# A change to a kernel

A Trainium2 kernel in Tile. Each change is traced through the code before it is run; then its result is given, and at the end why.

## The inputs

From the reference program:

~~~python
kernel_name = 'mk_seq_preln_d2_jaxref_r8_1abd85'
~~~

The reference program's inputs, by name, type and shape:

~~~text
L0_attn_z: float32 [2, 1024, 128]
L0_attn_wq: float32 [128, 64]
L0_attn_wk: float32 [128, 64]
L0_attn_wv: float32 [128, 64]
L0_attn_fcq_w: float32 [64, 1024]
L0_attn_fcq_b: float32 [1024]
L0_attn_fck_w: float32 [64, 1024]
L0_attn_fck_b: float32 [1024]
L0_attn_fcv_w: float32 [64, 1024]
L0_attn_fcv_b: float32 [1024]
L0_attn_fco_w: float32 [1024, 128]
L0_attn_fco_b: float32 [128]
L0_ffn_router_w: float32 [8, 128]
L0_ffn_up_proj: float32 [8, 128, 256]
L0_ffn_down_proj: float32 [8, 128, 128]
L1_attn_W_kv_down: float32 [128, 128]
L1_attn_W_k_up: float32 [128, 128]
L1_attn_W_v_up: float32 [128, 128]
L1_attn_W_q: float32 [128, 128]
L1_attn_W_q_rope: float32 [128, 32]
L1_attn_W_k_rope: float32 [128, 32]
L1_attn_W_o: float32 [128, 128]
L1_ffn_Wr1: float32 [128, 32]
L1_ffn_br1: float32 [32]
L1_ffn_Wr2: float32 [32, 8]
L1_ffn_br2: float32 [8]
L1_ffn_Ws1: float32 [128, 512]
L1_ffn_bs1: float32 [512]
L1_ffn_Ws2: float32 [512, 128]
L1_ffn_bs2: float32 [128]
L1_ffn_We1: float32 [8, 128, 512]
L1_ffn_be1: float32 [8, 512]
L1_ffn_We2: float32 [8, 512, 128]
L1_ffn_be2: float32 [8, 128]
~~~

## The kernel

This version passes the check below. Parts that the changes do not touch are left out, as marked.

~~~python
import math
from contextlib import ExitStack
import concourse.bass as bass
import concourse.tile as tile
from concourse import mybir
from concourse.bass_types import dram_disjoint_views
from concourse._compat import with_exitstack
from concourse.masks import make_identity
F32 = mybir.dt.float32
I32 = mybir.dt.int32
U32 = mybir.dt.uint32
AF = mybir.ActivationFunctionType
ALU = mybir.AluOpType
AX = mybir.AxisListType
ET = mybir.EngineType
P = 128
C = 128
NB = 2
T = 1024
NT = T // P
QB = 512
NQB = T // QB
TPB = QB // P
# ... lines 24 to 26 left out
H1, D1, DR = 16, 8, 32
NE = 8
NI = 4
def sorted_tiles(nt):
    return (2 * nt * 128 - NE) // 128 + NE
NS = sorted_tiles(NT)
def bc(ap, shape):
    return ap.to_broadcast(list(shape))
@with_exitstack
def two_layers(ctx, tc, a, out):
    nc = tc.nc
    const = ctx.enter_context(tc.tile_pool(name="const", bufs=1))
    psum = {}
    def enter_psum(stack, ns, nt, na):
        for k, bufs in (("s", ns), ("t", nt), ("a", na)):
            psum[k] = stack.enter_context(tc.tile_pool(name=f"ps{k}", bufs=bufs, space=bass.MemoryType.PSUM))
    small = ctx.enter_context(tc.tile_pool(name="small", bufs=4))
    def wide():
        return psum["s"].tile([P, 2 * QB], F32, tag="s", name="ps_s")
    def bank():
        return psum["t"].tile([P, QB], F32, tag="t", name="ps_t")
    def acc_bank():
        return psum["a"].tile([P, QB], F32, tag="a", name="ps_a")
# ... lines 50 to 54 left out
    xs = []
    for b in range(NB):
# ... lines 57 to 60 left out
        xs.append(xb)
    ident = const.tile([P, P], F32, tag="ident", name="ident")
    make_identity(nc, ident)
# ... lines 64 to 70 left out
    f0w = late0.enter_context(tc.tile_pool(name="f0w", bufs=1, side="right"))
    enter_psum(ctx, 2, 3, 1)
    def root(r, v, gap=1):
        n = r.shape[1]
        w, z = [small.tile([P, NT], F32, tag=f"rt{k}", name=f"rt{k}", bufs=1)[:, :n] for k in range(2)]
        nc.vector.tensor_scalar(w, v, EPS, None, ALU.add)
        nc.gpsimd.tensor_tensor(r, w, bc(neg_half, [P, n]), ALU.pow)
        for _ in range(gap):
            yield
        nc.vector.tensor_tensor(z, r, r, ALU.mult)
        nc.vector.tensor_tensor(z, z, w, ALU.mult)
        nc.vector.tensor_scalar(z, z, -0.5, 1.5, ALU.mult, ALU.add)
        nc.vector.tensor_tensor(r, r, z, ALU.mult)
    def shift(mv, rstd):
        nm = small.tile([P, NT], F32, tag="shift", name="shift", bufs=2)[:, :rstd.shape[1]]
        nc.vector.scalar_tensor_tensor(nm, mv[:, :, 0], -1.0, rstd, ALU.mult, ALU.mult)
        return nm
    def layernorm_steps(b, pool, got, bufs=2, tag="lnT", first=False, gap=1):
        xb = xs[b]
        stats = small.tile([P, NT, 6], F32, tag="bnst", name="bnst", bufs=2)
        mv = small.tile([P, NT, 2], F32, tag="bnmv", name="bnmv", bufs=2)
        for t in range(NT):
            nc.vector.bn_stats(stats[:, t, :], xb[:, t, :])
            nc.vector.bn_aggr(mv[:, t, :], stats[:, t, :])
            if t % 2 == 1:
                yield
        rstd = small.tile([P, NT], F32, tag="rstd", name="rstd", bufs=2)
        if first:
            nc.scalar.activation(rstd, mv[:, :, 1], AF.Sqrt, bias=eps_col)
            nc.vector.reciprocal(rstd, rstd)
        else:
            yield from root(rstd, mv[:, :, 1], gap)
            nm = shift(mv, rstd)
# ... lines 104 to 123 left out
    def picks(lg, nt, softmax_of_top, hots, gates):
# ... lines 125 to 130 left out
        mx, ssum, rs = t2("r_mx"), t2("r_sum"), t2("r_rs")
        nc.vector.tensor_reduce(mx[:, :, 0], lg, AX.X, ALU.max)
        nc.vector.tensor_tensor(lg, lg, bc(mx, shape), ALU.subtract)
# ... lines 134 to 136 left out
        nc.vector.tensor_reduce(ssum[:, :, 0], pr, AX.X, ALU.add)
        nc.vector.reciprocal(rs, ssum)
        nc.vector.tensor_tensor(pr, pr, bc(rs, shape), ALU.mult)
        def pick(values, tag, hot):
            m, r = t2(f"r_m{tag}"), t2(f"r_k{tag}")
            eq = t3("r_eq")
            nc.vector.tensor_reduce(m[:, :, 0], values, AX.X, ALU.max)
            nc.vector.tensor_tensor(eq, values, bc(m, shape), ALU.is_equal)
            nc.vector.tensor_tensor(eq, eq, rank, ALU.mult)
            nc.vector.tensor_reduce(r[:, :, 0], eq, AX.X, ALU.max)
            nc.vector.tensor_tensor(hot, eq, bc(r, shape), ALU.is_equal)
# ... lines 148 to 150 left out
        rest = t3("r_rest")
        nc.vector.scalar_tensor_tensor(rest, hots[0], -2.0, pr, ALU.mult, ALU.add)
        m2 = pick(rest, "2", hots[1])
# ... lines 154 to 156 left out
        if softmax_of_top:
            nc.vector.tensor_tensor(den, m2, m1, ALU.subtract)
            nc.scalar.activation(g2, den, AF.Exp, scale=0.5)
            nc.vector.tensor_scalar(den, g2, 1.0, None, ALU.add)
            nc.vector.reciprocal(g1, den)
            nc.vector.tensor_tensor(g2, g2, g1, ALU.mult)
        else:
            nc.vector.tensor_tensor(den, m1, m2, ALU.add)
            nc.vector.reciprocal(den, den)
            nc.vector.tensor_tensor(g1, m1, den, ALU.mult)
            nc.vector.tensor_tensor(g2, m2, den, ALU.mult)
    def gates0(b, got):
        ps = bank()
# ... lines 170 to 176 left out
        yield from picks(lg, NT, False, [hot1, hot2], [g1, g2])
        shape = [P, NT, NE]
        gate = small.tile(shape, F32, tag="gate0", name="gate0", bufs=NB)
        nc.vector.tensor_tensor(hot1, hot1, bc(g1, shape), ALU.mult)
        nc.vector.tensor_tensor(gate, hot2, bc(g2, shape), ALU.mult)
        nc.vector.tensor_tensor(gate, gate, hot1, ALU.add)
        got.append(gate)
    def route0(b, pool, tag, bufs, got, gap):
        yield from layernorm_steps(b, pool, got, bufs, tag, gap=gap)
        yield
        yield from gates0(b, got)
    def experts0(b, got, temp):
        units = [(n, e) for n in range(NQB) for e in range(NE)]
        begun = []
        def step(begin=True):
            lnT, gate = got
            fresh = int(begin and len(units) > 0)
            if fresh:
                n, e = units.pop(0)
                s = wide()
                for k in range(2):
                    nc.tensor.matmul(s[:, k * QB:(k + 1) * QB], up0[:, e, k * P:(k + 1) * P],
                                     lnT[:, n * QB:(n + 1) * QB], start=True, stop=True)
                h = temp[0]()
                nc.scalar.activation(h, s[:, :QB], AF.Silu)
                nc.vector.tensor_tensor(h, h, s[:, QB:], ALU.mult)
                begun.append((n, e, h))
            if len(begun) > fresh:
                n, e, h = begun.pop(0)
                ps = bank()
# ... lines 207 to 210 left out
                nc.vector.tensor_tensor(o, ps.rearrange("p (t c) -> p t c", c=C),
                                        bc(gate[:, n * TPB:(n + 1) * TPB, e:e + 1], [P, TPB, C]), ALU.mult)
                xv = xs[b][:, n * TPB:(n + 1) * TPB, :]
                nc.gpsimd.tensor_tensor(xv, xv, o, ALU.add)
            return len(units) + len(begun)
        return step
    def places(hots, got):
        nt = hots.shape[2]
        ns = sorted_tiles(nt)
        shape = [P, nt, NE]
        hot = small.tile([P, NT, NE], F32, tag="s_hot", name="s_hot", bufs=1)[:, :nt, :]
        nc.vector.tensor_tensor(hot, hots[:, 0], hots[:, 1], ALU.add)
        below = f1.tile([P, QB], F32, tag="r1", name="below")[:, :P]
        nc.vector.tensor_scalar(below, upper, 0.0, None, ALU.is_lt)
        yield
# ... lines 226 to 241 stand in the diff
        upto = small.tile([P, 1, NE], F32, tag="s_up", name="s_up", bufs=1)
        nc.vector.tensor_tensor(wide_e, bc(count, square), bc(steps128[:, :, :NE], square), ALU.is_gt)
        nc.vector.tensor_reduce(tiles, wide_e, AX.X, ALU.add)
        nc.vector.tensor_tensor(wide_e, bc(tiles.unsqueeze(1), square), before, ALU.mult)
        nc.vector.tensor_reduce(upto[:, 0, :], wide_e, AX.X, ALU.add)
        base = small.tile([P, 1, NE], F32, tag="s_bs", name="s_bs", bufs=1)
        nc.vector.tensor_tensor(base[:, 0, :], upto[:, 0, :], tiles, ALU.subtract)
        nc.vector.scalar_tensor_tensor(pos, bc(base, shape), float(P), pos, ALU.mult, ALU.add)
        yield
        rows = small.tile([P, 2 * NT], F32, tag="s_rw", name="s_rw", bufs=1)[:, :2 * nt].rearrange("p (k t) -> p k t", k=2)
        for k in range(2):
            nc.vector.tensor_tensor(hots[:, k], hots[:, k], pos, ALU.mult)
            nc.vector.tensor_reduce(rows[:, k], hots[:, k], AX.X, ALU.add)
        ge = small.tile([1, NS, NE], F32, tag="s_ge", name="s_ge", bufs=1)[:, :ns, :]
        ef = small.tile([1, NS], F32, tag="s_ef", name="s_ef", bufs=1)[:, :ns]
        ei = small.tile([1, NS], I32, tag="s_ei", name="s_ei", bufs=2)[:, :ns]
        nc.vector.tensor_tensor(ge, bc(nth[:, :ns].unsqueeze(2), [1, ns, NE]), bc(upto[:1], [1, ns, NE]), ALU.is_ge)
        nc.vector.tensor_reduce(ef, ge, AX.X, ALU.add)
        nc.vector.tensor_scalar(ei, ef, float(NE - 1), None, ALU.min)
        got += [rows, ei]
    def tokens_of(rows, gates, got):
        nt = rows.shape[2]
        ns = sorted_tiles(nt)
        n = 2 * nt
        rows = rows.rearrange("p k t -> p (k t)")
        ge = f1.tile([P, QB], F32, tag="r1", name="ge")[:, :n * (ns + 1)].rearrange("p (n s) -> p n s", n=n)
        nc.vector.tensor_tensor(ge, bc(rows.unsqueeze(2), [P, n, ns + 1]),
                                bc(steps128[:, :, :ns + 1], [P, n, ns + 1]), ALU.is_ge)
        low = small.tile([P, 2 * NT], F32, tag="s_lo", name="s_lo", bufs=1)[:, :n]
        nc.vector.tensor_reduce(low, ge[:, :, 1:], AX.X, ALU.add)
        nc.vector.scalar_tensor_tensor(low, low, -float(P), rows, ALU.mult, ALU.add)
        yield
        tile_hot = a1.tile([P, 2 * QB], F32, tag="hs", name="hot")[:, :2 * n * ns].rearrange("p (n o s) -> p n o s", n=n, o=2)
        nc.vector.tensor_tensor(tile_hot[:, :, 0, :], ge[:, :, :ns], ge[:, :, 1:], ALU.subtract)
        shape = [P, nt, ns]
        for k in range(2):
            th = tile_hot[:, k * nt:(k + 1) * nt]
            nc.vector.tensor_tensor(th[:, :, 1, :], th[:, :, 0, :], bc(gates[:, k].unsqueeze(2), shape), ALU.mult)
            nc.vector.tensor_tensor(th[:, :, 0, :], th[:, :, 0, :], bc(number[:, k, :nt].unsqueeze(2), shape), ALU.mult)
        yield
        place_hot = f1.tile([P, 2 * NT, P], F32, tag="place_hot", name="place_hot")
        for c in range(0, n, TPB):
            w = min(TPB, n - c)
            nc.vector.tensor_tensor(place_hot[:, c:c + w, :], bc(place.unsqueeze(1), [P, w, P]),
                                    bc(low[:, c:c + w].unsqueeze(2), [P, w, P]), ALU.is_equal)
# ... lines 287 to 294 stand in the diff
        idx = small.tile([P, NS], F32, tag="s_ix", name="s_ix", bufs=2)[:, :ns]
        nc.vector.scalar_tensor_tensor(idx, row, 0.0, nobody[:, :ns], ALU.is_equal, ALU.mult)
        to = small.tile([P, NS], U32, tag="s_to", name="s_to", bufs=NB)[:, :ns]
        nc.vector.scalar_tensor_tensor(to, row, -1.0, idx, ALU.add, ALU.add)
        idx = small.tile([P, NS], F32, tag="s_ix", name="s_ix", bufs=2)[:, :ns]
        nc.vector.tensor_scalar(idx, row, float(T), -float(T), ALU.is_gt, ALU.mult)
        nc.vector.scalar_tensor_tensor(idx, row, -1.0, idx, ALU.add, ALU.add)
        token = small.tile([P, NS], U32, tag="s_id", name="s_id", bufs=NB)[:, :ns]
        nc.vector.tensor_scalar(token, idx, 0.0, None, ALU.max)
        got += [token, to, gate]
    routed0 = {0: [], 1: []}
    with ExitStack() as st:
        w0 = st.enter_context(tc.tile_pool(name="w0", bufs=1))
        a0 = st.enter_context(tc.tile_pool(name="a0", bufs=1))
        dr = st.enter_context(tc.tile_pool(name="dr0", bufs=2, space=bass.MemoryType.DRAM))
        NP = H0 // 2
# ... lines 311 to 316 left out
        bias = {}
        for k in "qkv":
            bias[k] = load(w0, f"b{k}", [P, NP], a[f"fc{k}"][D0:D0 + 1, :].rearrange("o (j p) -> p (o j)", p=P),
# ... lines 320 to 323 left out
        before = const.tile([P, NE, NE], F32, tag="before", name="before")
# ... lines 325 to 329 left out
        nc.vector.tensor_tensor(before, bc(rank3[:, :1, :], [P, NE, NE]), rank3.rearrange("p e r -> p r e"), ALU.is_ge)
# ... lines 331 to 333 left out
        def latents(b):
            got = []
            yield from layernorm_steps(b, a0, got, first=(b == 0))
# ... lines 337 to 340 left out
            for n in range(NQB):
                yield
                cols = slice(n * QB, (n + 1) * QB)
                ps = bank()
# ... lines 345 to 347 left out
            ps = bank()
            for t in range(NT):
                nc.tensor.matmul(ps[:, t * D0:(t + 1) * D0], lnT[:, t * P:(t + 1) * P], wv, start=True, stop=True)
            nc.scalar.copy(zv.rearrange("p t d -> p (t d)"), ps)
        def output_weights():
            fcvT = w0.tile([P, NP, D0], F32, tag="fcvT", name="fcvT")
            ps = bank()
            for j in range(NP):
                nc.tensor.transpose(ps[:, j * D0:(j + 1) * D0], fcv[:, j * P:(j + 1) * P], ident[:D0, :D0])
            nc.vector.tensor_copy(fcvT.rearrange("p j d -> p (j d)"), ps)
            for n in range(2):
                yield
                ps = bank()
# ... lines 361 to 366 left out
                nc.scalar.copy(wout[:, n * NP // 2:(n + 1) * NP // 2, :], ps.rearrange("p (j c) -> p j c", c=C))
        def output_bias():
            ps = bank()
            for j in range(NP):
                nc.tensor.matmul(ps[:1, :C], bias["v"][:, j:j + 1], fco[:, j, :],
                                 start=(j == 0), stop=(j == NP - 1))
            row = w0.tile([1, C], F32, tag="obrow", name="obrow")
            nc.vector.tensor_tensor(row, ps[:1, :C], fco_b, ALU.add)
            ps = bank()
            nc.tensor.matmul(ps[:, :C], ones_row, row, start=True, stop=True)
            full = w0.tile([P, C], F32, tag="obias", name="obias")
            nc.vector.tensor_copy(full, ps[:, :C])
            return full
        pairs = {}
        def project_qk(b, pr, n):
# ... lines 382 to 385 left out
            z, cols = lat[b][0], slice(n * QB, (n + 1) * QB)
            got = []
            for h in range(2):
                ps = bank()
# ... lines 390 to 392 left out
            nc.vector.tensor_scalar(qk[:, 0, cols], got[0], bias["q"][:, pr:pr + 1], 1.0 / math.sqrt(D0),
                                    ALU.add, ALU.mult)
            nc.scalar.activation(qk[:, 1, cols], got[1], AF.Identity, bias=bias["k"][:, pr:pr + 1])
        units = [(b, pr, qt) for b in range(NB) for pr in range(NP) for qt in range(NT)]
        N = len(units)
        probs, probsT, sums, recips, accs, aoTs = {}, {}, {}, {}, {}, {}
# ... lines 399 to 412 left out
        def exponentials(i, s, nmx):
            b, pr, qt = units[i]
            if qt == 0:
                sums[b, pr] = small.tile([P, 2, NT], F32, tag="ssum0", name="ssum0", bufs=3)
# ... lines 417 to 422 left out
        def reciprocals(key):
            rs = small.tile([P, 2, NT], F32, tag="rs0", name="rs0", bufs=2)
            nc.vector.reciprocal(rs, sums.pop(key))
            return rs
        def scale(key, rs):
# ... lines 428 to 433 left out
            flat = dr.tile([2, T], F32, tag="flat", name="flat")
# ... lines 435 to 439 left out
        def fill(i, f):
            h, half = f // 2, f % 2
# ... lines 442 to 446 left out
        def evict(i, f, ps, copy):
            h, half = f // 2, f % 2
            copy(probsT[i][h][:, half * TPB:(half + 1) * TPB, :], ps.rearrange("p (j q) -> p j q", q=P))
        def values(i):
            b, pr, qt = units[i]
            key = b, pr, qt // TPB
# ... lines 453 to 475 left out
        with tc.manual_schedule(engines={ET.PE, ET.DVE, ET.Activation}):
# ... lines 477 to 483 left out
            routing = route0(0, f0w, "lnT", 1, routed0[0], 1)
            temp = [lambda: a0.tile([P, T], F32, tag="pT", name="h0", bufs=6)[:, :QB],
                    lambda: a0.tile([P, T], F32, tag="p", name="o0", bufs=4)[:, :QB]]
            experts = experts0(0, routed0[0], temp)
            for i in range(N + 3):
# ... lines 489 to 504 left out
                if done:
                    rs = reciprocals(done)
# ... lines 507 to 516 left out
                after = (b, pr + 1) if pr + 1 < NP else (b + 1, 0)
# ... lines 518 to 554 left out
    for o in range(2):
        rows, rot = slice(o * 64, o * 64 + 32), slice(o * 64 + 32, o * 64 + 64)
# ... lines 557 to 565 left out
    a1 = ctx.enter_context(tc.tile_pool(name="a1", bufs=1))
# ... lines 567 to 569 left out
    def prepare(b):
        got = []
        yield from layernorm_steps(b, a1, got, 1, gap=1 if b else 5)
# ... lines 573 to 581 left out
        def rotated(k, src, scale, keep, bufs):
            w = wqk1[k].rearrange("c m o d -> c m (o d)")
            keep[b] = o = [a1.tile([P, T], F32, tag=f"{k}{g}", name=f"{k}{g}", bufs=bufs) for g in range(2)]
            for n in range(NQB):
                cols = slice(n * QB, (n + 1) * QB)
                rot = a1.tile([P, QB], F32, tag="rot", name="rot", bufs=2)
                for m, dst, table in ((2, rot, sinT), (0, o[0][:, cols], cosT), (1, o[1][:, cols], cosT)):
                    yield
                    ps = bank()
                    nc.tensor.matmul(ps, w[:, m, :], src[:, cols], start=True, stop=True)
                    nc.vector.scalar_tensor_tensor(dst, ps, scale, table[:, cols], ALU.mult, ALU.mult)
                    if m < 2:
                        nc.gpsimd.tensor_tensor(o[m][:, cols], o[m][:, cols], rot, ALU.add)
        def queries():
            yield from rotated("q", lnT, 1.0 / math.sqrt(D1 + DR), qTs, 1)
        if b == 0:
            yield from queries()
        yield from latents()
        yield from rotated("k", ckvs[b], 1.0, kTs, 2)
        if b:
            yield from queries()
    def mask_queries(b, qt):
        qm = a1.tile([P, 8, P], F32, tag="qm", name="qm", bufs=2)
        for g in range(2):
            nc.gpsimd.tensor_tensor(qm[:, g * 4:(g + 1) * 4, :],
                                    bc(qTs[b][g][:, qt * P:(qt + 1) * P].unsqueeze(1), [P, 4, P]),
                                    bc(hmask.unsqueeze(2), [P, 4, P]), ALU.mult)
        qms[b, qt] = qm
    def spread_values(b):
        for n in range(NQB):
            ps = bank()
# ... lines 613 to 616 left out
            for h in range(4):
                nc.vector.tensor_copy(vx[:, n * TPB:(n + 1) * TPB, :, h * 32:h * 32 + D1],
                                      ps.rearrange("p (t g h d) -> p t g h d", t=TPB, g=4, d=D1)[:, :, :, h, :])
    with tc.manual_schedule(engines={ET.PE, ET.DVE, ET.Activation, ET.Pool}):
        temp[:] = [lambda: a1.tile([P, 2 * T], F32, tag="pT", name="h0", bufs=2)[:, :QB],
                   lambda: a1.tile([P, 2 * T], F32, tag="p", name="o0", bufs=2)[:, :QB]]
        routing = route0(1, a1, "k0", 2, routed0[1], 5)
        while experts():
            for _ in range(2):
                next(routing, None)
        for _ in routing:
# ... lines 628 to 630 left out
        experts = experts0(1, routed0[1], temp)
        experts()
        while experts():
            for _ in range(2):
                left += next(steps, 1) is None
        for _ in steps:
# ... lines 637 to 640 left out
    w2 = ctx.enter_context(tc.tile_pool(name="w2", bufs=1, side="right"))
# ... lines 642 to 644 left out
    bs1 = load(w2, "bs1", [P, NI], a["bs1"], nc.gpsimd)
    be1 = load(w2, "be1", [P, NE * NI], a["be1"].rearrange("p e i -> p (e i)"), nc.gpsimd)
    bs1h = w2.tile([P, NI], F32, tag="bs1h", name="bs1h")
    nc.gpsimd.tensor_scalar(bs1h, bs1, 0.5, None, ALU.mult)
    be2 = load(w2, "be2", [P, NE * C], bc(a["be2"].rearrange("(o e) c -> o (e c)", o=1), [P, NE * C]), nc.gpsimd)
    bs2 = load(w2, "bs2", [P, C], bc(a["bs2"].rearrange("c o -> o c"), [P, C]), nc.gpsimd)
    ws1 = load(w2, "ws1", [C, NI * P], a["ws1"], nc.gpsimd)
    ws2 = load(w2, "ws2", [P, NI, C], a["ws2"].rearrange("(i p) c -> p i c", p=P), nc.gpsimd)
    we1 = load(w2, "we1", [C, NE * NI * P], a["we1"].rearrange("e c d -> c e d"), nc.gpsimd)
    we2 = load(w2, "we2", [P, NE * NI * C], a["we2"].rearrange("e (i p) c -> p (e i) c", p=P), nc.gpsimd)
    f1 = ctx.enter_context(tc.tile_pool(name="f1", bufs=1, side="right"))
    dr1 = ctx.enter_context(tc.tile_pool(name="dr1", bufs=1, space=bass.MemoryType.DRAM))
    normed, results, views = [], [], []
    for b in range(NB):
        normed.append(dr1.tile([T, C], F32, tag="normed", name="normed", bufs=NB))
        results.append(nc.dram_tensor(f"results{b}", (2 * T + NS * P, C), F32).ap())
        views.append(dram_disjoint_views(results[b], NS))
    upper = load(w2, "upper", [P, P], a["c_causal"], nc.gpsimd)
    ones = w2.tile([P, P], F32, tag="ones", name="ones")
    nc.gpsimd.memset(ones, 1.0)
# ... lines 665 to 671 left out
    def route1(b, t0, nt, tag_y, tag_n):
        if t0 == 0:
            y = a1.tile([P, T], F32, tag=tag_y, name="y1", bufs=1 if tag_y == "ckv" else 2)
            ys[b] = y.rearrange("p (t c) -> p t c", c=C)
            norms[b] = a1.tile([C, T], F32, tag=tag_n, name="lnT1", bufs=1 if tag_n == "lnT" else 2)
            gains[b] = small.tile([P, 2, NT], F32, tag="s_g", name="s_g", bufs=NB)
            hots[b] = small.tile([P, 2, NT, NE], F32, tag="s_h", name="s_h", bufs=NB)
        y, lnT = ys[b], norms[b]
        tiles = slice(t0, t0 + nt)
        cols = slice(t0 * P, (t0 + nt) * P)
        n = nt * P
        mv = small.tile([P, NT, 2], F32, tag="bnmv", name="bnmv", bufs=2)
        stats = small.tile([P, NT, 6], F32, tag="bnst", name="bnst", bufs=2)
        for t in range(t0, t0 + nt):
            nc.vector.bn_stats(stats[:, t, :], xs[b][:, t, :])
# ... lines 687 to 693 stand in the diff
                                 scale=rstd[:, q:q + 1])
        yield
        ps = bank()
        for q in range(nt):
            t = t0 + q
            nc.tensor.transpose(ps[:, q * P:(q + 1) * P], y[:, t, :], ident)
        nc.scalar.copy(lnT[:, cols], ps[:, :n])
        if nt > 1:
            nc.sync.dma_start(out=normed[b][t0 * P:(t0 + nt) * P, :].rearrange("(t p) c -> p t c", p=P),
                              in_=y[:, tiles, :])
        nc.gpsimd.tensor_tensor(xs[b][:, tiles, :], xs[b][:, tiles, :], bc(bs2.unsqueeze(1), [P, nt, C]), ALU.add)
        yield
        r1 = f1.tile([P, QB], F32, tag="r1", name="r1")
        nc.vector.memset(r1[32:33, :n], 1.0)
        ps = bank()
        nc.tensor.matmul(ps[:32, :n], wr1, lnT[:, cols], start=True, stop=True)
        nc.vector.tensor_scalar(r1[:32, :n], ps[:32, :n], br1, 0.0, ALU.add, ALU.max)
        yield
        ps = bank()
        for q in range(nt):
            nc.tensor.matmul(ps[:, q * NE:(q + 1) * NE], r1[:33, q * P:(q + 1) * P], wr2, start=True, stop=True)
        logits = small.tile([P, NT, NE], F32, tag="r_lg", name="r_lg", bufs=1)[:, :nt, :]
        nc.vector.tensor_copy(logits, ps[:, :nt * NE].rearrange("p (t e) -> p t e", e=NE))
        yield from picks(logits, nt, True, [hots[b][:, k, tiles, :] for k in range(2)],
                         [gains[b][:, k, tiles].unsqueeze(2) for k in range(2)])
        yield
    def send1(b, nt):
        got = []
        yield from places(hots[b][:, :, :nt], got)
        rows, tiles_of[b] = got
        yield
        got = []
# ... lines 726 to 740 stand in the diff
        def fetch(s0):
            got[s0] = f1.tile([P, TPB, C], F32, tag="back", name="back", bufs=2)
            for s in range(s0, min(s0 + TPB, ns)):
                nc.gpsimd.indirect_dma_start(
                    out=got[s0][:, s - s0, :], out_offset=None, in_=normed[b][:nt * P, :],
                    in_offset=bass.IndirectOffsetOnAxis(ap=token[:, s:s + 1], axis=0))
        def turn(s0):
            n = min(TPB, ns - s0)
            _, v = nc.values_load_multi_w_load_instructions(
                tiles_of[b][:, s0:s0 + n], engines={ET.PE, ET.DVE}, min_val=0, max_val=NE - 1,
                skip_runtime_bounds_check_because="a count that is limited to NE - 1")
            vals.update(zip(range(s0, s0 + n), v))
            ps = bank()
            for q in range(n):
                nc.tensor.transpose(ps[:, q * P:(q + 1) * P], got[s0][:, q, :], ident)
            xT[s0] = f1.tile([C, TPB * P], F32, tag="xT1", name="xT1", bufs=2)
            nc.scalar.copy(xT[s0][:, :n * P], ps[:, :n * P])
            if s0 and s0 + TPB < ns:
# ... lines 759 to 819 stand in the diff
        nc.sync.dma_start(out=out[b, rows, :].rearrange("(t p) c -> p t c", p=P), in_=xs[b][:, t0:t0 + nt, :])
    def combine1(b, nt):
        z = a1.tile([P, 2, NT, C], F32, tag="pT", name="z", bufs=2)
        groups = [(t0, min(TPB, nt - t0)) for t0 in range(0, nt, TPB)]
        for t0, n in groups:
            for k in range(2):
                rows = k * T + t0 * P
                nc.sync.dma_start(out=z[:, k, t0:t0 + n], in_=results[b][rows:rows + n * P, :].rearrange("(t p) c -> p t c", p=P))
        for _ in range(4):
            yield
        for t0, n in groups:
            yield
            xv = xs[b][:, t0:t0 + n, :]
            for k in range(2):
                nc.vector.tensor_tensor(xv, z[:, k, t0:t0 + n], xv, ALU.add)
            store(b, t0, n)
# ... lines 836 to 852 stand in the diff
                    nc.tensor.matmul(ps[:, q * C:(q + 1) * C], hs[:, i, q * P:(q + 1) * P], ws2[:, 2 * i2 + i, :],
                                     start=(i == 0), stop=(i == 1))
            nc.vector.scalar_tensor_tensor(xv, ps, 0.5, xv, ALU.mult, ALU.add)
            yield
    with ExitStack():
        units = [(b, qt, pr) for b in range(NB) for qt in range(NT) for pr in range(8)]
        N = len(units)
        probs, probsT, sums, recips, accs, outs = {}, {}, {}, {}, {}, {}
        def short(i):
            return i < N and units[i][1] < TPB
        def scores(i):
            b, qt, pr = units[i]
            nk = (qt + 1) * P
            if short(i):
                both = wide()
                s = [both[:, h * QB:(h + 1) * QB] for h in range(2)]
            else:
                s = [wide(), wide()]
            for n in range((nk + QB - 1) // QB):
                w = min(QB, nk - n * QB)
                for h in range(2):
                    rows = slice(h * 64, h * 64 + 64)
                    nc.tensor.matmul(s[h][:, n * QB:n * QB + w], qms[b, qt][rows, pr, :],
                                     kTs[b][pr // 4][rows, n * QB:n * QB + w], start=True, stop=True)
            return s
        def maximum(i, s, to):
            nk = (units[i][1] + 1) * P
            nmx = small.tile([P, 1], F32, tag="nmx", name="nmx", bufs=4)
            nc.vector.tensor_tensor_reduce(to[:, :nk], s[:, :nk], cmask[:, T - nk:], -1.0, 3e38,
                                           ALU.add, ALU.min, nmx)
            return nmx
        def maxima(i, s):
            if short(i):
                return s, [maximum(i, s[h], s[h]) for h in range(2)]
            p = a1.tile([P, 2, T], F32, tag="p", name="p", bufs=2)
            return [p[:, h, :] for h in range(2)], [maximum(i, s[h], p[:, h, :]) for h in range(2)], p
        def exponentials(i, s, nmx, p=None):
            b, qt, pr = units[i]
            nk = (qt + 1) * P
            if pr == 0:
                sums[b, qt] = small.tile([P, H1], F32, tag="ssum1", name="ssum1", bufs=2)
            if p is None:
                p = a1.tile([P, 2, T], F32, tag="p", name="p", bufs=2)
            probs[i] = p
            for h in range(2):
                head = pr // 4 * 8 + h * 4 + pr % 4
                nc.scalar.activation(p[:, h, :nk], s[h][:, :nk], AF.Exp, bias=nmx[h], scale=-1.0,
                                     accum_out=sums[b, qt][:, head:head + 1])
        def blocks(i):
            return [(h, j) for h in range(2) for j in range(units[i][1] + 1)]
        def fill(i, f):
            ps = bank()
            for c, (h, j) in enumerate(blocks(i)[4 * f:4 * f + 4]):
                nc.tensor.transpose(ps[:, c * P:(c + 1) * P], probs[i][:, h, j * P:(j + 1) * P], ident)
            return ps
        def evict(i, f, ps, copy):
# ... lines 909 to 925 stand in the diff
        def values(i):
            b, qt, pr = units[i]
            if pr == 0:
                accs[b, qt] = acc_bank()
            acc = accs[b, qt]
            for j in range(qt + 1):
                for h in range(2):
                    g = pr // 4 * 2 + h
                    k = j % 2
                    to = (g + 2 * k) % 4
                    nc.tensor.matmul(acc[to * 32:(to + 1) * 32, k * P:(k + 1) * P],
# ... lines 937 to 939 left out
            if pr == 7:
                n = min(2, qt + 1) * P
                aoT = small.tile([H1 * D1, 2 * P], F32, tag="ao1", name="ao1", bufs=1)
                nc.vector.tensor_tensor(aoT[:, :n], acc[:, :n], recips.pop((b, qt))[:, :n], ALU.mult)
                outs[b, qt] = aoT
        def project_out(b, qt):
            ps = bank()
            aoT = outs.pop((b, qt))
            for k in range(min(2, qt + 1)):
                nc.tensor.matmul(ps[:, :C], aoT[:, k * P:(k + 1) * P], wo1[:, k, :], start=(k == 0),
                                 stop=(k == min(1, qt)))
            xv = xs[b][:, qt, :]
# ... lines 952 to 958 stand in the diff
                    (N // 2 + 8 * TPB + 3, route1(1, 0, TPB, "k0", "k1")), (0, shared1(1, 0)),
                    (last, route1(1, TPB, 3, "k0", "k1")), (0, send1(1, NT - 1))]
# ... lines 961 to 967 stand in the diff
            for i in range(N + 3):
                ends = units[i - 1][:2] if 1 <= i <= N and units[i - 1][2] == 7 else None
                ahead = short(i) and short(i + 1)
                if i < N and i not in issued:
                    if ahead:
                        issue(i)
                    else:
# ... lines 975 to 980 stand in the diff
                    probsT[i - 1] = a1.tile([P, 2 * NT, P], F32, tag="pT", name="pT", bufs=2)
                    for f in range(nf):
                        ps.append(fill(i - 1, f))
                        if f == 0 and not short(i - 1):
                            evict(i - 1, 0, ps[0], nc.scalar.copy)
                if i < N:
                    if i in issued:
# ... lines 988 to 995 stand in the diff
                        turn = nf == 1 and i % 2 == 0
                        evict(i - 1, 0, ps[0], nc.scalar.copy if turn else nc.vector.tensor_copy)
                        if nf > 1:
                            evict(i - 1, 1, ps[1], nc.scalar.copy)
# ... lines 1000 to 1015 stand in the diff
                    b, qt, pr = units[i]
                    if b == 0 and qt >= 2 and (i % 2 or qt >= NT - 2) and (left > 6 or (qt, pr) >= (NT - 2, 3)):
                        next(steps, None)
                        left -= 1
                    if (b, qt, pr) == (0, NT - 1, 4):
                        for _ in steps:
                            pass
                    if qt + 1 < NT and pr == 0:
                        mask_queries(b, qt + 1)
                    elif b + 1 < NB and (qt, pr) == (NT - 1, 5):
                        mask_queries(b + 1, 0)
            def run(*steps):
                return any([next(g, N) is None for g in steps])
# ... lines 1029 to 1043 stand in the diff
                pass
            store(1, NT - 1, 1)
def _arrays(i):
    import numpy as np
    def row(v):
        return np.asarray(v).reshape(1, -1)
    def rotary(w):
        w = np.asarray(w)
        return [w, w[:, DR // 2:], w[:, :DR // 2]]
    def heads_and_rotary(w, r):
# ... lines 1054 to 1057 left out
    f1 = {k: np.asarray(i[f"L1_ffn_{k}"]) for k in
          ("Wr1", "br1", "Wr2", "br2", "Ws1", "bs1", "Ws2", "bs2", "We1", "be1", "We2", "be2")}
    a = {
# ... lines 1061 to 1067 left out
        "wr1": f1["Wr1"], "br1": f1["br1"].reshape(-1, 1),
        "wr2": np.concatenate([f1["Wr2"], row(f1["br2"])], 0),
        "ws1": f1["Ws1"], "bs1": f1["bs1"].reshape(NI, P).T, "ws2": f1["Ws2"], "bs2": f1["bs2"].reshape(-1, 1),
        "we1": f1["We1"], "be1": f1["be1"].reshape(NE, NI, P).transpose(2, 0, 1),
        "we2": f1["We2"], "be2": f1["be2"],
# ... lines 1073 to 1081 left out
    for h in range(8):
        hmask[h * D1:(h + 1) * D1, h] = 1.0
    hmask[64:] = 1.0
    a["c_hmask"] = hmask
    a["c_causal"] = np.triu(np.full((P, P), NEG, f), 1)
    a["c_rank"] = np.broadcast_to(np.arange(NE, 0, -1).astype(f), (P, NT, NE))
    return {k: np.ascontiguousarray(v) for k, v in a.items()}
def kernel(**inputs):
    import concourse.bacc as bacc
    from concourse.bass_utils import run_bass_kernel_spmd
# ... lines 1092 to 1100 left out
~~~

## The check

Each version is built for the chip and then run in the instruction-level simulator with its race detector on. The run must end, and the outputs must be finite and agree with the reference within bounds. A version can fail by a data race, a semaphore race, a deadlock, NaN or inf, wrong values, a read of memory that it has not written, or a refusal by the build. The simulator fills memory that was never written with NaN and refuses most reads of bytes that still belong to an earlier tile. Tile gives a tile its slot at its first write; tiles of one tag take their slots in the order in which the code first writes them, while other ready work may be reordered; a deadlock over slots is found when the kernel is built. The race detector takes semaphore waits and drains, with what follows from them, as order. Queue order serves between TensorE's matmuls and transposes, except in the row-tile case below; on another engine it does not order a compute instruction's write after an earlier compute instruction's read, whatever the distance. It also counts as data races, when nothing orders them, two engines on one PSUM bank and 32-partition quadrant, reads included; two matmuls from different row tiles of one tiling mode into one bank and quadrant; and two Pool instructions in which different Q7 cores both read or both write the same 16 partitions, the cores being counted from each operand's start partition. A wait on an engine's compute instruction covers its earlier compute instructions. Most reads of SBUF or PSUM bytes last written under another tensor's name are refused, padding included.

## Change 1, to the kernel above

~~~diff
--- before.py
+++ after.py
@@ -226,16 +226,16 @@
         flat = hot.rearrange("p t e -> p (t e)")
         n = nt * NE
         ps = bank()
-        nc.tensor.matmul(ps[:, :n], below, flat, start=True, stop=False)
-        for d in range(1, nt):
-            nc.tensor.matmul(ps[:, d * NE:n], ones, flat[:, :n - d * NE], start=False, stop=(d == nt - 1))
-        total = bank()
-        nc.tensor.matmul(total[:, :n], ones, flat, start=True, stop=True)
-        count = small.tile([P, NE, 1], F32, tag="s_cnt", name="s_cnt", bufs=1)
-        nc.vector.tensor_reduce(count[:, :, 0], total[:, :n].rearrange("p (t e) -> p e t", e=NE), AX.X, ALU.add)
-        pos = small.tile([P, NT, NE], F32, tag="s_pos", name="s_pos", bufs=1)[:, :nt, :]
-        nc.vector.tensor_copy(pos, ps[:, :n].rearrange("p (t e) -> p t e", e=NE))
-        yield
+        nc.tensor.matmul(ps[:, :n], below, flat, start=True, stop=True)
+        nc.tensor.matmul(ps[:, n:2 * n], ones, flat, start=True, stop=True)
+        both = small.tile([P, 2, NT, NE], F32, tag="s_pos", name="s_pos", bufs=1)[:, :, :nt, :]
+        nc.vector.tensor_copy(both, ps[:, :2 * n].rearrange("p (k t e) -> p k t e", k=2, e=NE))
+        pos, upto_tile = both[:, 0], both[:, 1]
+        for t in range(1, nt):
+            nc.vector.tensor_tensor(upto_tile[:, t, :], upto_tile[:, t, :], upto_tile[:, t - 1, :], ALU.add)
+        yield
+        nc.vector.tensor_tensor(pos[:, 1:, :], pos[:, 1:, :], upto_tile[:, :nt - 1, :], ALU.add)
+        count = upto_tile[:, nt - 1, :].unsqueeze(2)
         square = [P, NE, NE]
         wide_e = small.tile(square, F32, tag="s_sq", name="s_sq", bufs=1)
         tiles = small.tile([P, NE], F32, tag="s_tl", name="s_tl", bufs=1)
@@ -287,8 +287,13 @@
             yield
         at = bank()
         for c in range(n):
-            nc.tensor.matmul(at[:, :2 * ns], place_hot[:, c, :], tile_hot[:, c].rearrange("p o s -> p (o s)"),
+            nc.tensor.matmul(at[:2 * ns, :P], tile_hot[:, c].rearrange("p o s -> p (o s)"), place_hot[:, c, :],
                              start=(c == 0), stop=(c == n - 1))
+        atT = f1.tile([P, QB], F32, tag="r1", name="atT")[:2 * ns, :P]
+        nc.scalar.copy(atT, at[:2 * ns, :P])
+        yield
+        at = bank()
+        nc.tensor.transpose(at[:, :2 * ns], atT, ident[:2 * ns, :2 * ns])
         gate = small.tile([P, NS], F32, tag="s_gt", name="s_gt", bufs=NB)[:, :ns]
         nc.scalar.copy(gate, at[:, ns:2 * ns])
         row = at[:, :ns]
@@ -687,7 +692,7 @@
             nc.vector.bn_aggr(mv[:, t, :], stats[:, t, :])
         yield
         rstd = small.tile([P, NT], F32, tag="rstd", name="rstd", bufs=2)[:, tiles]
-        yield from root(rstd, mv[:, tiles, 1])
+        yield from root(rstd, mv[:, tiles, 1], 6 if nt == 1 else 1)
         nm = shift(mv[:, tiles], rstd)
         for q in range(nt):
             nc.scalar.activation(y[:, t0 + q, :], xs[b][:, t0 + q, :], AF.Identity, bias=nm[:, q:q + 1],
@@ -726,15 +731,17 @@
         yield from tokens_of(rows, gains[b][:, :, :nt], got)
         rows_of[b] = got
         yield
-    def hidden1(ps, bias):
+    def biased1(ps, bias):
         h = f1.tile([P, NI * P], F32, tag="h1", name="h1", bufs=3)
         nc.vector.tensor_tensor(h.rearrange("p (f t) -> p f t", f=NI), ps.rearrange("p (f t) -> p f t", f=NI),
                                 bc(bias.unsqueeze(2), [P, NI, P]), ALU.add)
         th = f1.tile([P, NI * P], F32, tag="th1", name="th1", bufs=1)
         nc.scalar.activation(th, h, AF.Tanh, scale=0.5)
+        return h, th
+    def hidden1(h, th):
         nc.vector.scalar_tensor_tensor(h, th, 1.0, h, ALU.add, ALU.mult)
         return h
-    def experts1(b, nt):
+    def experts1(b, nt, lead):
         got, xT, vals, u, h = {}, {}, {}, {}, {}
         token, to, gate = rows_of[b]
         ns = token.shape[1]
@@ -759,61 +766,70 @@
                 fetch(s0 + TPB)
         fetch(0)
         fetch(TPB)
-        yield
-        yield
+        for _ in range(lead):
+            yield
         turn(0)
-        for i in range(ns + 3):
+        o = {}
+        for i in range(ns + 4):
             yield
+            if i >= 4:
+                j = i - 4
+                nc.scalar.mul(o[j], o[j], gate[:, j:j + 1])
+                nc.gpsimd.indirect_dma_start(
+                    out=views[b][j], out_offset=bass.IndirectOffsetOnAxis(ap=to[:, j:j + 1], axis=0),
+                    in_=o.pop(j), in_offset=None)
+            if 2 <= i <= ns + 1:
+                h[i - 2] = hidden1(*h[i - 2])
             if i < ns:
                 ps = bank()
                 nc.tensor.matmul(ps, xT[i // TPB * TPB][:, i % TPB * P:(i % TPB + 1) * P],
                                  we1[:, bass.ds(vals[i] * (NI * P), NI * P)], start=True, stop=True)
                 u[i] = f1.tile([P, NI * P], F32, tag="u1", name="u1", bufs=2)
                 nc.scalar.copy(u[i], ps)
-                if i % TPB == TPB - 1 and i + 1 < ns:
-                    turn(i + 1)
             if 1 <= i <= ns:
                 ps = bank()
                 for f in range(NI):
                     nc.tensor.transpose(ps[:, f * P:(f + 1) * P], u[i - 1][:, f * P:(f + 1) * P], ident)
-                h[i - 1] = hidden1(ps, be1[:, bass.ds(vals[i - 1] * NI, NI)])
-            if i >= 3:
+                h[i - 1] = biased1(ps, be1[:, bass.ds(vals[i - 1] * NI, NI)])
+            if 3 <= i <= ns + 2:
                 j = i - 3
                 ps = bank()
                 for f in range(NI):
                     nc.tensor.matmul(ps[:, :C], h[j][:, f * P:(f + 1) * P],
                                      we2[:, bass.ds((vals[j] * NI + f) * C, C)],
                                      start=(f == 0), stop=(f == NI - 1))
-                o = f1.tile([P, C], F32, tag="o1", name="o1", bufs=4)
-                nc.vector.scalar_tensor_tensor(o, ps[:, :C], 0.5, be2[:, bass.ds(vals[j] * C, C)],
+                o[j] = f1.tile([P, C], F32, tag="o1", name="o1", bufs=4)
+                nc.vector.scalar_tensor_tensor(o[j], ps[:, :C], 0.5, be2[:, bass.ds(vals[j] * C, C)],
                                                ALU.mult, ALU.add)
-                nc.scalar.mul(o, o, gate[:, j:j + 1])
-                nc.gpsimd.indirect_dma_start(
-                    out=views[b][j], out_offset=bass.IndirectOffsetOnAxis(ap=to[:, j:j + 1], axis=0),
-                    in_=o, in_offset=None)
+            if i % TPB == TPB - 1 and i + 1 < ns:
+                turn(i + 1)
     def all_experts1(b, t):
         gate = small.tile([P, 2, NE], F32, tag="gate1", name="gate1", bufs=1)
         for k in range(2):
             nc.vector.tensor_tensor(gate[:, k, :], hots[b][:, k, t, :], bc(gains[b][:, k, t:t + 1], [P, NE]), ALU.mult)
         nc.vector.tensor_tensor(gate[:, 0, :], gate[:, 0, :], gate[:, 1, :], ALU.add)
-        h = {}
-        for i in range(NE + 2):
+        h, o = {}, {}
+        for i in range(NE + 3):
+            if i >= 3:
+                nc.scalar.mul(o[i - 3], o[i - 3], gate[:, 0, i - 3:i - 2])
+                nc.gpsimd.tensor_tensor(xs[b][:, t, :], xs[b][:, t, :], o.pop(i - 3), ALU.add)
+            if 1 <= i <= NE:
+                h[i - 1] = hidden1(*h[i - 1])
             if i < NE:
                 ps = bank()
                 for f in range(NI):
                     c = (i * NI + f) * P
                     nc.tensor.matmul(ps[:, f * P:(f + 1) * P], we1[:, c:c + P], norms[b][:, t * P:(t + 1) * P],
                                      start=True, stop=True)
-                h[i] = hidden1(ps, be1[:, i * NI:(i + 1) * NI])
-            if i >= 2:
+                h[i] = biased1(ps, be1[:, i * NI:(i + 1) * NI])
+            if 2 <= i <= NE + 1:
                 e = i - 2
                 ps = bank()
                 for f in range(NI):
                     nc.tensor.matmul(ps[:, :C], h[e][:, f * P:(f + 1) * P], we2[:, (e * NI + f) * C:(e * NI + f + 1) * C],
                                      start=(f == 0), stop=(f == NI - 1))
-                o = f1.tile([P, C], F32, tag="o1", name="o1", bufs=4)
-                nc.vector.scalar_tensor_tensor(o, ps[:, :C], 0.5, be2[:, e * C:(e + 1) * C], ALU.mult, ALU.add)
-                nc.vector.scalar_tensor_tensor(xs[b][:, t, :], o, gate[:, 0, e:e + 1], xs[b][:, t, :], ALU.mult, ALU.add)
+                o[e] = f1.tile([P, C], F32, tag="o1", name="o1", bufs=4)
+                nc.vector.scalar_tensor_tensor(o[e], ps[:, :C], 0.5, be2[:, e * C:(e + 1) * C], ALU.mult, ALU.add)
             yield
     def store(b, t0, nt):
         rows = slice(t0 * P, (t0 + nt) * P)
@@ -836,17 +852,25 @@
     def shared1(b, n):
         cols = slice(n * QB, (n + 1) * QB)
         xv = xs[b][:, n * TPB:(n + 1) * TPB, :].rearrange("p t c -> p (t c)")
+        begun = None
+        def end():
+            h, th = begun
+            nc.vector.scalar_tensor_tensor(h, th, 1.0, h, ALU.add, ALU.mult)
         for i2 in range(NI // 2):
             hs = a1.tile([P, 2 * QB], F32, tag="hs", name="hs").rearrange("p (i n) -> p i n", i=2)
             for i in (0, 1):
+                if i:
+                    end()
                 f = 2 * i2 + i
                 x, h = bank(), hs[:, i, :]
                 nc.tensor.matmul(x, ws1[:, f * P:(f + 1) * P], norms[b][:, cols], start=True, stop=True)
                 nc.scalar.activation(h, x, AF.Identity, bias=bs1[:, f:f + 1])
-                th = f1.tile([P, NI * P], F32, tag="th1", name="th1", bufs=1)
+                th = a1.tile([P, QB], F32, tag="rot", name="ths", bufs=2)
                 nc.scalar.activation(th, x, AF.Tanh, bias=bs1h[:, f:f + 1], scale=0.5)
-                nc.vector.scalar_tensor_tensor(h, th, 1.0, h, ALU.add, ALU.mult)
+                begun = h, th
                 yield
+            end()
+            yield
             ps = bank()
             for q in range(TPB):
                 for i in (0, 1):
@@ -909,17 +933,15 @@
             n = min(4, len(blocks(i)) - 4 * f)
             copy(probsT[i][:, 4 * f:4 * f + n, :], ps[:, :n * P].rearrange("p (j q) -> p j q", q=P))
         def reciprocals(key):
-            rs = small.tile([P, H1], F32, tag="rs1", name="rs1", bufs=2)
-            nc.vector.reciprocal(rs, sums.pop(key))
             full = small.tile([P, H1 + H1 // 2, D1], F32, tag="rsw1", name="rsw1", bufs=1)
-            nc.vector.tensor_copy(full[:, :H1, :], bc(rs.unsqueeze(2), [P, H1, D1]))
-            nc.vector.tensor_copy(full[:, H1:, :], full[:, :H1 // 2, :])
-            return full
+            total = sums.pop(key)
+            nc.vector.reciprocal(full[:, :H1, :], bc(total.unsqueeze(2), [P, H1, D1]))
+            nc.vector.reciprocal(full[:, H1:, :], bc(total[:, :H1 // 2].unsqueeze(2), [P, H1 // 2, D1]))
+            return full.rearrange("p h d -> p (h d)")
         def spread(key, full):
             ps = bank()
-            flat = full.rearrange("p h d -> p (h d)")
             for k in range(2):
-                nc.tensor.matmul(ps[:, k * P:(k + 1) * P], flat[:, k * 64:k * 64 + P], ident, start=True, stop=True)
+                nc.tensor.matmul(ps[:, k * P:(k + 1) * P], full[:, k * 64:k * 64 + P], ident, start=True, stop=True)
             r = small.tile([P, 2 * P], F32, tag="recip1", name="recip1", bufs=1)
             nc.scalar.copy(r, ps[:, :2 * P])
             recips[key] = r
@@ -952,7 +974,7 @@
             nc.vector.tensor_tensor(xv, ps[:, :C], xv, ALU.add)
         with tc.manual_schedule(engines={ET.PE, ET.DVE, ET.Activation, ET.Pool}):
             steps = prepare(1)
-            experts = experts1(0, NT)
+            experts = experts1(0, NT, 1)
             last = N // 2 + 8 * (NT - 1) + 3
             side = [(N // 2 + 3, route1(0, 0, TPB, "ckv", "lnT")), (0, route1(0, TPB, TPB, "ckv", "lnT")),
                     (0, send1(0, NT)), (0, shared1(0, 0)), (0, shared1(0, 1)),
@@ -961,7 +983,7 @@
             def work(i):
                 while side and i >= side[0][0] and next(side[0][1], N) is not None:
                     side.pop(0)
-            issued = {}
+            issued, ended = {}, None
             def issue(i):
                 s = scores(i)
                 issued[i] = maxima(i, s)
@@ -975,6 +997,9 @@
                         s = scores(i)
                 if ahead:
                     issue(i + 1)
+                if ended:
+                    spread(*ended)
+                ended = None
                 ps = []
                 if 1 <= i <= N:
                     nf = (len(blocks(i - 1)) + 3) // 4
@@ -988,8 +1013,6 @@
                         exponentials(i, *issued.pop(i))
                     else:
                         exponentials(i, *maxima(i, s))
-                if ends:
-                    full = reciprocals(ends)
                 if ps:
                     del probs[i - 1]
                     if short(i - 1):
@@ -1000,16 +1023,17 @@
                     else:
                         for f in range(1, nf):
                             evict(i - 1, f, ps[f], nc.scalar.copy if f == 3 else nc.vector.tensor_copy)
+                if ends:
+                    ended = ends, reciprocals(ends)
+                if i >= last:
+                    work(i)
                 if 2 <= i <= N + 1:
                     values(i - 2)
                     if units[i - 2] == (0, NT - 1, 7):
                         spread_values(1)
-                if ends:
-                    spread(ends, full)
                 if i >= 3 and units[i - 3][2] == 7:
                     project_out(*units[i - 3][:2])
-                for _ in range(2 if i >= last else 1):
-                    work(i)
+                work(i)
                 if i >= N // 2 + 8 * TPB and i % 2:
                     next(experts, None)
                 if i < N:
@@ -1029,15 +1053,19 @@
             shared, routing = shared1(1, 1), route1(1, NT - 1, 1, "k0", "k1")
             while side:
                 work(N)
-                run(experts) or run(routing)
-            after = experts1(1, NT - 1)
+                run(experts) or run(shared)
+            lead = 4
+            after = experts1(1, NT - 1, lead)
+            run(after)
+            for _ in range(lead):
+                run(routing)
+                run(experts) or run(shared)
             while run(experts):
                 run(after)
-                run(routing)
             combining = combine1(0, NT)
             while run(after):
-                run(routing, combining) or run(shared)
-            while run(routing, shared):
+                run(shared) or run(routing, combining)
+            while run(routing, combining):
                 pass
             dense, combining = all_experts1(1, NT - 1), combine1(1, NT - 1)
             while run(combining, dense):
~~~

### Trace

**Step 1. Inventory in diff order.**
- `places`: one bank takes two `start=True` groups (`below`, `ones`). `both` (tag `s_pos`) replaces `pos` and `s_cnt`, and a running sum over tiles gives `upto_tile`.
- `tokens_of`: product transposed, `at[:2*ns, :P]`; `atT` in f1 tag `r1`, one more yield, a transpose back.
- `route1`: root gap 6 for `nt == 1`.
- `biased1`/`hidden1`: the combine is split off, so `th1` (bufs=1) lives across a yield.
- `experts1`: `lead` yields, one more stage, `turn` moved to the end of the trip.
- `all_experts1`: one more stage, accumulation on Pool.
- `shared1`: `th` moves to a1 tag `rot` (bufs=2), `end()`, 4 yields per `i2`.
- `reciprocals`/`spread`: reciprocal of a broadcast, `rs1` gone; the spread is one unit later.
- Main loop: `work` placement, `ended`.
- Tail: order of `experts`, `shared`, `routing`, `after`, `combining`.

**Step 2. `places`.** With nt=8, n=64, the groups use columns 0..63 and 64..127. The second `start=True` clears the has_written bits of the bank but, as the Trainium skill's PSUM page states, no data. Neither group accumulates further. After the loop `upto_tile[t]` is the sum over tiles 0..t, `pos[1:]` adds `upto_tile[:nt-1]`, and `count` is the last tile's entry. The old shifted matmuls gave the same sum. With nt=7 the slice `[:, :, :nt, :]` pairs with 2·56 PSUM columns. Values agree.

**Step 3. `tokens_of`.** ns is 23 for nt=8 and 21 for nt=7. The stationary operand is [128, 46] and the moving one [128, 128], so the output is [46, 128]. The copy writes all 46 rows of `atT`, and the transpose with `ident[:46, :46]` fills [128, 46]. Could `atT` wait for `ge` in the single `r1` slot? The last read of `ge` is the `tile_hot` subtraction, two yields earlier. `route1` also uses `r1`, but it never runs beside `send1` inside `side`, and `routing` now starts after `side` is empty. No slot cycle here.

**Step 4. `th1`, `h1`, `u1` within `experts1`.** Trip i runs `hidden1(i-2)` before `biased1(i-1)`, so th(i-2) is read before th(i-1) is written. For `h1`, tiles i-3, i-2 and i-1 are live at trip i, which is 3 of 3 slots. `u[i]` is written before `u[i-1]` is transposed, 2 of 2 slots. One instance alone fits.

**Step 5. Do `experts` and `after` meet in `th1` or `u1`?** N=128. `experts` yields 1+27=28 times; the main loop calls it at odd i from 97 to 129, 17 calls, leaving 11. Let p be the number of yields in `picks`; lines 134 to 136, 148 to 150 and 154 to 156 are left out, and the names they must define leave room for about three. `route1` has 6+p yields, `send1` 12, `shared1` 8. From i=67 on:
- p=3: the b=0 work takes 46 calls (i=67..112), `route1(1,0)` ends at 121, `shared1(1,0)` at 126, `route1(1,4)` at 130. `while side` then makes 13 trips: `experts` takes 11, and on trip 12 it runs out and `run(shared)` starts.
- p=2: 9 trips remain, leaving `experts` 2 yields. The four-trip lead loop finishes it and calls `shared` on its third and fourth trips.
- p=0: 3 trips, then 4 lead trips, leaving 4. `after` gets calls 2..5, and call 5 only does `turn(0)`.

`after` writes `u1` at call 6 and `th1` at call 7, past the end of `experts` in all these cases. No slot cycle.

**Step 6. `hs` between `tile_hot` and `shared1(1, 1)`.** For p=3 shared starts after send1's 12th yield, while `tile_hot` is last read before the 11th. The single slot is free.

**Step 7. What does `shared1(1, 1)` read?** `cols = slice(n * QB, (n + 1) * QB)` with n=1 is 512..1023, and its first instruction is `nc.tensor.matmul(x, ws1[...], norms[b][:, cols], ...)`. That covers tiles 4..7 of `norms[1]`. The writers of `norms[1]` are:
- `route1(1, 0, TPB)`: columns 0..511, and it allocates the tile.
- `route1(1, TPB, 3)`: columns 512..895.
- `routing = route1(1, NT - 1, 1)`: columns 896..1023, by `nc.scalar.copy(lnT[:, cols], ps[:, :n])`.

The question is whether `routing` reaches that copy before `shared` starts. Its yields before the copy are 1 after the statistics, 6 in `root` (gap 6), and 1 after `y`. The copy is in the 9th call.

**Step 8. Tail order.** Calls of `routing` before `while run(after)`: none in `while side`, which now has `run(experts) or run(shared)`, then four in the lead loop. After that, `while run(after): run(shared) or run(routing, combining)` takes `shared` first until it ends. So `routing` stands at 4 calls while `shared` makes every remaining call; the 9th comes only after `shared` has finished. For p=3 the first matmul comes on trip 12 of `while side`, before `routing` has started. For p=2 it comes on the third lead trip, at routing call 3. For p=0 or 1 it comes on the first trip of the last loop, at call 4. In every case it precedes the write. The before version ran `run(routing, combining) or run(shared)`, so `routing` ended first; the change removes that order.

**Step 9. Could something else hold those columns?** The tile is a fresh `lnT1` from tag `k1`, whose slots earlier held the `kTs` tiles. Columns 896..1023 have no write under the name `lnT1` before this read. Tile derives waits from the order of the traced accesses, so a later write does not order an earlier read after it. The bytes still belong to a K tile. The same early `shared` also does `nc.vector.scalar_tensor_tensor(xv, ps, 0.5, xv, ...)` on `xs[1]` tiles 4..7 before `routing` computes y for tile 7, after its statistics were taken in call 1. The values would be wrong as well, but that comes later.

**Step 10. Remaining places.** For `spread(*ended)`: unit i-1 ends at i, the spread comes at i+1, and `values(i-1)` pops `recips` later in that same trip. `rsw1` with one slot is refilled 8 units later. At i >= last=123 the early `work` follows `project_out(1, 6)` at i=122. The Pool add in `all_experts1` has only SBUF operands. `rot` is free of `prepare(1)`, which is drained at unit (0, 7, 4). `turn(i + 1)` at the trip's end still precedes trip i+1's matmul.

**Step 11. Weighing.** The read of `norms[1][:, 896:1024]` before its only write follows for every yield count considered, and precedes the polluted `xs`. The slot checks closed. The forecast is a refused read of bytes not written under that tile.

Verdict before the run: it reads memory that it has not written, or goes out of bounds (chance of passing: 4 in 100).

### Result

The version read memory that it had not written, or went out of bounds.

~~~text
RuntimeError: Attempt to read data for sbuf tensor lnT1_13744 (id: 1748) accessed memory that's potentially conflicting with
  - k1_8920 (line 589, id: 1067)
~~~

## Trying a fix

Steps 7 to 9 found this fault: `lnT1_13744` is `norms[1]`, whose columns 896 to 1023 `shared` reads before `routing` writes them, and `k1_8920` (line 589, id 1067) is the K tile that held those bytes; id 1748 belongs to `lnT1_13744`.

~~~diff
--- before.py
+++ after.py
@@ -1054,5 +1054,5 @@
             while side:
                 work(N)
-                run(experts) or run(shared)
+                run(experts)
             lead = 4
             after = experts1(1, NT - 1, lead)
@@ -1060,11 +1060,11 @@
             for _ in range(lead):
                 run(routing)
-                run(experts) or run(shared)
+                run(experts)
             while run(experts):
                 run(after)
             combining = combine1(0, NT)
             while run(after):
-                run(shared) or run(routing, combining)
-            while run(routing, combining):
+                run(routing, combining) or run(shared)
+            while run(routing, combining) or run(shared):
                 pass
             dense, combining = all_experts1(1, NT - 1), combine1(1, NT - 1)
~~~

`shared` now makes its first call only after `routing` and `combining` have ended, so all of `norms[1]` is written and tile 7 of `xs[1]` is normalised first. The last loop drains `shared` if `after` ends early. `experts` and `after` keep their relative calls, and the single `hs` slot is no longer contended inside `side`. The remaining risk is a fault hidden behind the first one, for instance over slots or the deferred stages. Chance of passing: 82 in 100.

The patched version passed the check.

The pass confirms that the fault lay in the order of `shared` and `routing`; the patched version was not run on a chip. The patch cures it, but gives up `shared` as filler in the trips of `while side` and the lead loop that remain once `experts` has ended. `shared` also waits for `combining`, which its operands do not need. The forecast calls `hs` "no longer contended inside `side`"; step 6 had found that slot free for p=3. No hunk was tested alone.

## Why change 1 failed

The deciding rule is in the check's text and the message bears it out: most reads of SBUF or PSUM bytes last written under another tensor's name are refused, and this matmul's read of `norms[1]` is one of them. Before the change, `run(routing, combining) or run(shared)` let `shared` advance only once `routing` had ended, and `while side` never called it.

A chip would be harmed: no wait makes an earlier read follow a later write, so tile 7's shared expert would multiply old K values (not run).

The trace in hindsight. Steps 7 and 8 decided it, and the result settles step 9's claim that the bytes still belonged to a K tile.

One step is false. Step 3 puts the last read of `ge` "two yields earlier" than `atT`; it is five, one after `tile_hot` and four in the `place_hot` loop, which step 5's total of 12 for `send1` already needs. The slot stays free.

Step 5 guessed the yields of `picks` from left-out lines; the fault holds for 0, 1, 2 and 3. Step 9's second fault, `xs[1]` changed before y of tile 7, is absent from the patched version, since `shared` starts only after `routing` has ended.

To carry over. When a change reorders hand-scheduled generators, list for each one the column range it reads and the generator that writes it, then check that the call that writes the range comes before the call in which the reader first reads it.
